# A change to a kernel

A Trainium2 kernel in Tile. Each change is traced through the code before it is run; then its result is given, and at the end why.

## The inputs

From the reference program:

~~~python
kernel_name = 'mk_flamingo_gated_d1_seqx_r2_7afba2'
~~~

The reference program's inputs, by name, type and shape:

~~~text
x: float32 [8, 512, 1024]
ctx_2048: float32 [8, 512, 1024]
mask_Bx1x2048_fk1: float32 [8, 1, 1024]
g_xattn: float32 [1]
g_ffn: float32 [1]
L0_xattn_Wq: float32 [512, 512]
L0_xattn_bq: float32 [512]
L0_xattn_Wk: float32 [512, 512]
L0_xattn_bk: float32 [512]
L0_xattn_Wv: float32 [512, 512]
L0_xattn_bv: float32 [512]
L0_ffn_input2: float32 [1024, 1024]
L0_ffn_scale: float32 []
L0_ffn_scale1: float32 []
~~~

## The kernel

This version passes the check below. Parts that the changes do not touch are left out, as marked.

~~~python
from contextlib import ExitStack
import concourse.bass as bass
import concourse.tile as tile
from concourse import mybir
from concourse.masks import make_identity
from concourse._compat import with_exitstack
F32 = mybir.dt.float32
FR = mybir.dt.float32r
BF = mybir.dt.bfloat16
I32 = mybir.dt.int32
AF = mybir.ActivationFunctionType
ALU = mybir.AluOpType
AX = mybir.AxisListType
PSUM = bass.MemoryType.PSUM
DRAM = bass.MemoryType.DRAM
NB, C, T, H, D = 8, 512, 1024, 16, 32
NG = 4
HG = 4
EPS = 1e-5
BIG = 1000.0
KS = 101
KM = 103
RND = 1.5 * 2.0 ** 20
QSUB = 2.0 ** -6
EARLY = (2, 1, 2, 1)
def n_early(b, g):
    return 0 if b == NB - 1 else EARLY[g]
def on_dve(n0, j, p):
    if n0 == 2:
        return j == 7
    if n0 == 1:
        return p == 1 and j in (4, 7)
    return j in (4, 7) or (p == 1 and j == 2)
@with_exitstack
def tile_gated_xattn_ffn(
    ctx: ExitStack,
    tc: tile.TileContext,
    x: bass.AP,
# ... lines 39 to 52 left out
):
    nc = tc.nc
    isq = 1.0 / (D ** 0.5)
    ET = mybir.EngineType
    ctx.enter_context(tc.manual_schedule(engines={ET.PE, ET.Activation, ET.DVE, ET.Pool}))
    const = ctx.enter_context(tc.tile_pool(name="const", bufs=1))
    dram = ctx.enter_context(tc.tile_pool(name="dram", bufs=1, space=DRAM))
    qhd = [dram.tile([C, T], F32, name=f"qh{b}") for b in range(NB)]
    qld = [dram.tile([C, T], F32, name=f"ql{b}") for b in range(NB)]
    khd = [dram.tile([C, T], F32, name=f"kh{b}") for b in range(NB)]
    kld = [dram.tile([C, T], F32, name=f"kl{b}") for b in range(NB)]
    vd = [dram.tile([T, C], F32, name=f"v{b}") for b in range(NB)]
    mqd = dram.tile([NB, 5, T], F32, name="mqd")
    mkd = dram.tile([NB, 7, T], F32, name="mkd")
    msd = [dram.tile([H, 2, T], F32, name=f"ms{b}") for b in range(NB)]
    rsd = [dram.tile([H, T], F32, name=f"rs{b}") for b in range(NB)]
    rid = [dram.tile([H, T], F32, name=f"ri{b}") for b in range(NB)]
    ident = const.tile([128, 128], F32, name="ident")
    make_identity(nc, ident)
    identb = const.tile([128, 128], BF, name="identb")
    nc.vector.tensor_copy(identb, ident)
    ones = const.tile([128, D], F32, name="ones")
    nc.vector.memset(ones, 1.0)
    nhalf = const.tile([128, 1], F32, name="nhalf")
    nc.vector.memset(nhalf, -0.5)
    def col(ap1, name):
        t = const.tile([128, 1], F32, name=name)
        nc.sync.dma_start(out=t, in_=ap1.partition_broadcast(128))
        return t
# ... lines 82 to 87 left out
    rsc = const.tile([128, 1], F32, name="rsc")
    nc.vector.reciprocal(rsc, sc)
    nc.vector.tensor_tensor(tf, tf, rsc, ALU.mult)
    rsc1 = const.tile([128, 1], F32, name="rsc1")
    nc.vector.reciprocal(rsc1, sc1)
    nc.vector.tensor_tensor(tf, tf, rsc1, ALU.mult)
    q2 = const.tile([128, T // 128, T], BF, name="q2")
    smc = const.tile([128, NB, T // 128], F32, name="smc")
    nc.sync.dma_start(out=smc, in_=mask.rearrange("b o (j p) -> p (b o) j", p=128))
    tm64 = const.tile([64, NB * 2, 32], F32, name="tm64")
# ... lines 98 to 102 left out
    nc.vector.tensor_scalar(tm64, tm64, tg[0:64], None, ALU.mult)
    def load_k(kt, b, h0, n):
        hs = khd[b][h0 * D:(h0 + n) * D, :].rearrange("(h d) t -> d h t", d=D)
        ls = kld[b][h0 * D:(h0 + n) * D, :].rearrange("(h d) t -> d h t", d=D)
        nc.sync.dma_start(out=kt[0:32, 0:n, :], in_=hs)
        nc.sync.dma_start(out=kt[32:64, 0:n, :], in_=hs)
        nc.sync.dma_start(out=kt[64:96, 0:n, :], in_=ls)
        nc.sync.dma_start(
            out=kt[96:103, 0:n, :], in_=mkd[b].unsqueeze(1).broadcast_to([7, n, T])
        )
    def load_q(qt, b, h0, n, t0, tn):
        hs = qhd[b][h0 * D:(h0 + n) * D, t0:t0 + tn].rearrange("(h d) t -> d h t", d=D)
        ls = qld[b][h0 * D:(h0 + n) * D, t0:t0 + tn].rearrange("(h d) t -> d h t", d=D)
        nc.sync.dma_start(out=qt[0:32, 0:n, :], in_=ls)
        nc.sync.dma_start(out=qt[32:64, 0:n, :], in_=hs)
        nc.sync.dma_start(out=qt[64:96, 0:n, :], in_=hs)
        nc.sync.dma_start(
            out=qt[96:101, 0:n, :],
            in_=mqd[b][:, t0:t0 + tn].unsqueeze(1).broadcast_to([5, n, tn]),
        )
    def quant0(y, t):
        nc.vector.tensor_scalar(
            t.bitcast(I32), y.bitcast(I32), 0x7F800000, None, ALU.bitwise_and
        )
        nc.vector.tensor_scalar(t, t, QSUB, RND, ALU.max, ALU.mult)
        nc.gpsimd.tensor_tensor(y, y, t, ALU.add)
    def quant1(y, t, q):
        nc.vector.tensor_tensor(q, y, t, ALU.subtract)
    with ExitStack() as actx:
        wp = actx.enter_context(tc.tile_pool(name="w", bufs=1))
        xraw = actx.enter_context(tc.tile_pool(name="xraw", bufs=2))
        craw = actx.enter_context(tc.tile_pool(name="craw", bufs=2))
        xcp = actx.enter_context(tc.tile_pool(name="xc", bufs=16))
        stg = actx.enter_context(tc.tile_pool(name="stg", bufs=2))
        tmp_ = actx.enter_context(tc.tile_pool(name="tmb", bufs=2))
        ekp = actx.enter_context(tc.tile_pool(name="ek", bufs=2))
        junk = actx.enter_context(tc.tile_pool(name="junk", bufs=2))
        sm = actx.enter_context(tc.tile_pool(name="sma", bufs=2))
        pp = actx.enter_context(tc.tile_pool(name="pp", bufs=3, space=PSUM))
        pq = actx.enter_context(tc.tile_pool(name="pq", bufs=2, space=PSUM))
# ... lines 143 to 147 left out
        def tm_load(b):
            t = tmp_.tile([128, T], F32, name="tmb")
            nc.sync.dma_start(out=t, in_=mask[b, 0].partition_broadcast(128))
            tmb[b] = t
        def prep_w(nm, w, s):
            hi = wp.tile([128, 4, C], FR, name=f"w{nm}h")
            lo = wp.tile([128, 4, C], FR, name=f"w{nm}l")
            for c in range(4):
                raw = stg.tile([128, C], F32, name="full")
# ... lines 157 to 164 left out
        def prep_bias(nm, bb, s):
            t = wp.tile([128, 4], F32, name=f"b{nm}c")
            nc.sync.dma_start(out=t, in_=bb.rearrange("(o p) -> p o", p=128))
            if s is not None:
                nc.vector.tensor_scalar(t, t, s, None, ALU.mult)
            bcol[nm] = t
        def px_load(b, c):
            xr = xraw.tile([128, T], F32, name="xr")
            nc.sync.dma_start(out=xr, in_=x[b, bass.ts(c, 128), :])
            xst[b, c] = [xr]
        def px1(b, c, h):
            if h == 0:
                xst[b, c].append(sm.tile([128, 2, 6], F32, name="bst"))
            xr, st = xst[b, c][0:2]
            nc.vector.bn_stats(st[:, h, :], xr[:, bass.ts(h, 512)])
        def px2(b, c):
            st = xst[b, c][1]
            mv = sm.tile([128, 2], F32, name="bmv")
            nc.vector.bn_aggr(mv, st.rearrange("p a b -> p (a b)"))
            w = sm.tile([128, 4], F32, name="bw")
# ... lines 185 to 195 left out
        def px3(b, c, h):
            xr, _, r, nb = xst[b, c]
            xs = xr[:, bass.ts(h, 512)]
            nc.scalar.activation(xs, xs, AF.Identity, bias=nb, scale=r)
        def px4(b, c, h):
            xs = xst[b, c][0][:, bass.ts(h, 512)]
            nc.gpsimd.tensor_tensor(xs, xs, tmb[b][:, bass.ts(h, 512)], ALU.mult)
        def px5(b, c, h):
            xs = xst[b, c][0][:, bass.ts(h, 512)]
            t = xcp.tile([128, 2, 512], FR, name="xc")
            nc.scalar.copy(t[:, 0, :], xs)
            xc["x", b, c, h] = t
        def px6(b, c, h):
            xs = xst[b, c][0][:, bass.ts(h, 512)]
            t = xc["x", b, c, h]
            nc.gpsimd.tensor_tensor(
                t[:, 1, :], xs, t[:, 0, :].bitcast(F32), ALU.subtract
            )
        cst = {}
        def pc1(b, c, h):
            cr = craw.tile([128, 512], F32, name="cr")
            nc.sync.dma_start(out=cr, in_=src[b, bass.ts(c, 128), bass.ts(h, 512)])
            cst[b, c, h] = cr
        def pc2(b, c, h):
            cr = cst[b, c, h]
            nc.gpsimd.tensor_tensor(cr, cr, tmb[b][:, bass.ts(h, 512)], ALU.mult)
        def pc3(b, c, h):
            t = xcp.tile([128, 2, 512], FR, name="xc")
            nc.scalar.copy(t[:, 0, :], cst[b, c, h])
            xc["c", b, c, h] = t
        def pc4(b, c, h):
            t = xc["c", b, c, h]
            nc.gpsimd.tensor_tensor(
                t[:, 1, :], cst[b, c, h], t[:, 0, :].bitcast(F32), ALU.subtract
            )
        def mask_rows():
            f = stg.tile([64, 4, 128], F32, name="full")
            m8 = f[:, 3, :]
            nc.sync.dma_start(out=m8, in_=mask.rearrange("b o (a c) -> (b o a) c", c=128))
            mr = ekp.tile([64, 12, 128], FR, name="ekt")
# ... lines 236 to 259 left out
        def q2a(k):
            w = ekp.tile([128, 2, T], F32, name="ekt")
            nc.sync.dma_start(out=w[:, 0, :], in_=in2[bass.ts(k, 128), :])
            nc.vector.tensor_scalar(w[:, 0, :], w[:, 0, :], sc1, None, ALU.mult)
            quant0(w[:, 0, :], w[:, 1, :])
            q2s[k] = w
        def q2b(k):
            quant1(q2s[k][:, 0, :], q2s[k][:, 1, :], q2[:, k, :])
        PASSES = ((0, 0), (0, 1), (1, 0))
        def chain_mm(ch, ps, n0, n1):
            kind, b, o, h = ch
            for n in range(n0, n1):
                wi, xi = PASSES[n // 4]
                c = n % 4
                if kind == "v":
                    lhsT = xc["c", b, c, h][:, xi, bass.ts(o, 128)]
                    rhs = wt["v"][wi][:, c, :]
                else:
                    lhsT = wt[kind][wi][:, c, bass.ts(o, 128)]
                    rhs = xc["x" if kind == "q" else "c", b, c, h][:, xi, :]
                nc.tensor.matmul(
                    out=ps, lhsT=lhsT, rhs=rhs, start=(n == 0), stop=(n == 11)
                )
        evs = {}
        def ev1(ch, ps):
            kind, b, o, h = ch
            full = stg.tile([128, 512], F32, name="full")
            evs[ch] = [full]
            if kind == "v":
                j = 4 * h + o
                nc.vector.scalar_tensor_tensor(
                    full, bvb, smc[:, b, j:j + 1], ps, ALU.mult, ALU.add
                )
                nc.sync.dma_start(out=vd[b][bass.ts(j, 128), :], in_=full)
            else:
                nc.vector.scalar_tensor_tensor(
                    full, tmb[b][:, bass.ts(h, 512)], bcol[kind][:, o:o + 1], ps,
                    ALU.mult, ALU.add,
                )
        def ev2(ch):
            hi = stg.tile([128, 512], FR, name="hi")
            nc.scalar.copy(hi, evs[ch][0])
            evs[ch].append(hi)
        def ev3(ch):
            kind, b, o, h = ch
            full, hi = evs.pop(ch)
            lo = stg.tile([128, 512], FR, name="lo")
            nc.gpsimd.tensor_tensor(lo, full, hi.bitcast(F32), ALU.subtract)
            dh, dl = (qhd, qld) if kind == "q" else (khd, kld)
            nc.sync.dma_start(
                out=dh[b][bass.ts(o, 128), bass.ts(h, 512)], in_=hi.bitcast(F32)
            )
            nc.sync.dma_start(
                out=dl[b][bass.ts(o, 128), bass.ts(h, 512)], in_=lo.bitcast(F32)
            )
        exq = []
        def early(b):
            ld, tiles = {}, []
            for g in range(NG):
                n = n_early(b, g)
                if n == 0:
                    continue
                box = {}
                def load(b=b, g=g, n=n, box=box):
                    kt = ekp.tile([KM, 2, T], F32, name="ekt")
                    load_k(kt, b, g * HG, n)
                    qt = ekp.tile([KS, 2, T], F32, name="eqt")
                    load_q(qt, b, g * HG, n, 0, T)
                    box["k"], box["q"] = kt, qt
                    box["st"] = sm.tile([128, 2, n, 8], F32, name="est")
                def tl(i, tt, b=b, g=g, n=n, box=box):
                    kt, qt, st = box["k"], box["q"], box["st"]
                    ps = pp.tile([128, T], F32, name="pp")
                    for h in range(2):
                        nc.tensor.matmul(
                            out=ps[:, bass.ts(h, 512)],
                            lhsT=qt[0:KS, i, bass.ts(tt, 128)].bitcast(FR),
                            rhs=kt[0:KS, i, bass.ts(h, 512)].bitcast(FR),
                            start=True,
                            stop=True,
                        )
                    nm = st[:, 0, i, tt:tt + 1]
                    nc.vector.tensor_reduce(nm, ps, AX.X, ALU.max, negate=True)
                    def ex():
                        jk = junk.tile([128, T], BF, name="jk")
                        nc.scalar.activation(
                            jk, ps, AF.Exp, bias=nm, accum_out=st[:, 1, i, tt:tt + 1]
                        )
                    exq.append(ex)
                def fin1(n=n, box=box):
                    st = box["st"]
                    tp = pp.tile([128, T], F32, name="pp")
                    for z in range(2):
                        nc.tensor.transpose(
                            tp[0:n * 8, bass.ts(z, 128)],
                            st[:, z].rearrange("p i t -> p (i t)"),
                            ident,
                        )
                    box["tp"] = tp
                def fin2(b=b, g=g, n=n, box=box):
                    tp, nr, h0 = box["tp"], n * 8, g * HG
                    me = sm.tile([16, 2, 128], FR, name="emh")
                    nc.vector.tensor_copy(me[0:nr, 0, :], tp[0:nr, 0:128])
                    nc.vector.tensor_tensor(
                        me[0:nr, 1, :], tp[0:nr, 0:128], me[0:nr, 0, :].bitcast(F32), ALU.subtract
                    )
                    rr = sm.tile([16, 128], F32, name="err")
                    nc.vector.tensor_copy(rr[0:nr], tp[0:nr, 128:256])
                    for i in range(n):
                        nc.sync.dma_start(
                            out=msd[b][h0 + i].rearrange("z (a c) -> a z c", c=128),
                            in_=me[bass.ts(i, 8)].bitcast(F32),
                        )
                    nc.sync.dma_start(
                        out=rsd[b][h0:h0 + n, :].rearrange("h (a c) -> (h a) c", c=128),
                        in_=rr[0:nr],
                    )
                k0 = len(tiles)
                ld.setdefault(max(0, k0 - 12), []).append(load)
                for i in range(n):
                    for tt in range(8):
                        tiles.append((lambda i=i, tt=tt, tl=tl: tl(i, tt), None))
                tiles[-1] = (tiles[-1][0], (fin1, fin2))
            return ld, tiles
        todo = {}
        def at(i, fn, *a):
            todo.setdefault(i, []).append((fn, a))
        def run(i):
            for fn, a in todo.pop(i, ()):
                fn(*a)
# ... lines 390 to 394 left out
        for c in range(4):
# ... lines 396 to 400 left out
            for f in (px3, px4, px5, px6):
                f(0, c, 0)
                f(0, c, 1)
        prep_w("k", wkT, None)
        prep_bias("k", bk, None)
        prep_w("v", wvT, None)
        bvb = wp.tile([128, C], F32, name="bvb")
        nc.sync.dma_start(out=bvb, in_=bv.partition_broadcast(128))
# ... lines 409 to 411 left out
        NSUB = 72
        for b in range(NB):
# ... lines 414 to 418 left out
            if b + 1 < NB:
                at(z + 6, tm_load, b + 1)
                for c in range(4):
                    y = z + 16 + 8 * c
# ... lines 423 to 435 left out
        for b in range(NB):
            chains = [("q", b, o, h) for h in range(2) for o in range(4)]
            for h in range(2):
                chains += [("k", b, o, h) for o in range(4)]
                chains += [("v", b, o, h) for o in range(4)]
            ld, tiles = early(b - 1) if b > 0 else ({}, [])
            nx = 0
            for f in ld.pop(0, ()):
                f()
            for i, ch in enumerate(chains):
                ps = pq.tile([128, 512], F32, name="pq")
                for k in range(3):
                    sub = b * NSUB + 3 * i + k
                    chain_mm(ch, ps, 4 * k, 4 * k + 4)
                    want = -(-(3 * i + k + 1) * len(tiles) // NSUB)
                    new = None
                    if nx < want:
                        for f in ld.pop(nx, ()):
                            f()
                        tiles[nx][0]()
                        at(sub + 1, exq.pop())
                        if tiles[nx][1] is not None:
                            f1, f2 = tiles[nx][1]
                            at(sub + 5, f1)
                            at(sub + 6, f2)
                        nx += 1
                    run(sub)
                at(sub + 1, ev1, ch, ps)
                if ch[0] != "v":
                    at(sub + 2, ev2, ch)
                    at(sub + 3, ev3, ch)
        for i in range(NB * NSUB, NB * NSUB + 12):
            run(i)
    kp = ctx.enter_context(tc.tile_pool(name="kst", bufs=2))
    qp_ = ctx.enter_context(tc.tile_pool(name="qst", bufs=3))
    vp = ctx.enter_context(tc.tile_pool(name="vp", bufs=9))
    pt = ctx.enter_context(tc.tile_pool(name="pt", bufs=8))
    ap_ = ctx.enter_context(tc.tile_pool(name="acc", bufs=2))
    tp_ = ctx.enter_context(tc.tile_pool(name="tail", bufs=1))
    xp = ctx.enter_context(tc.tile_pool(name="xp", bufs=2))
    op_ = ctx.enter_context(tc.tile_pool(name="ob", bufs=2))
    smb = ctx.enter_context(tc.tile_pool(name="smb", bufs=4))
    p_pre = ctx.enter_context(tc.tile_pool(name="p_pre", bufs=2, space=PSUM))
    p_qk = ctx.enter_context(tc.tile_pool(name="p_qk", bufs=2, space=PSUM))
    p_av = ctx.enter_context(tc.tile_pool(name="p_av", bufs=1, space=PSUM))
    p_m = ctx.enter_context(tc.tile_pool(name="p_m", bufs=1, space=PSUM))
    units = [(b, g, hf) for b in range(NB) for g in range(NG) for hf in range(2)]
    NU = len(units)
    NS = 8 * NU
    ktile = {}
    qtile = {}
    vt = {}
    xt = {}
    sched = {}
    def at(s, pos, fn):
        sched.setdefault((s, pos), []).append(fn)
    def run(s, pos):
        for fn in sched.pop((s, pos), ()):
            fn()
    def load_unit(u):
        b, g, hf = units[u]
        if hf == 0:
            kt = kp.tile([KM, HG, T], F32, name="kt")
            load_k(kt, b, g * HG, HG)
            ktile[b, g] = kt
        qt = qp_.tile([KM, HG, 512], F32, name="qt")
        load_q(qt, b, g * HG, HG, hf * 512, 512)
        n = n_early(b, g)
        if n:
            nc.sync.dma_start(
                out=qt[101:103, 0:n, :],
                in_=msd[b][g * HG:g * HG + n, :, bass.ts(hf, 512)].rearrange(
                    "h r t -> r h t"
                ),
            )
        qtile[u] = qt
    def load_x(b, g):
        t = xp.tile([128, T], F32, name="xt")
        nc.sync.dma_start(out=t, in_=x[b, bass.ts(g, 128), :])
        xt[b, g] = t
    def load_v(b, j):
        t = vp.tile([128, C], F32, name="vt")
        nc.sync.dma_start(out=t, in_=vd[b][bass.ts(j, 128), :])
        vt[b, j] = t
    def pre_atoms(u):
        b, g, hf = units[u]
        n0 = n_early(b, g)
        n = HG - n0
        box = {}
        def one(i, tt, sh):
            if "mx" not in box:
                box["mx"] = smb.tile([128, n, 4, 2], F32, name="mx")
            ps = p_pre.tile([128, 512], F32, name="ps_pre")
            nc.tensor.matmul(
                out=ps,
                lhsT=qtile[u][0:KS, n0 + i, bass.ts(tt, 128)].bitcast(FR),
                rhs=ktile[b, g][0:KS, n0 + i, bass.ts(sh, 512)].bitcast(FR),
                start=True,
                stop=True,
            )
            nc.vector.tensor_reduce(
                box["mx"][:, i, tt, sh:sh + 1], ps, AX.X, ALU.max
            )
        def fin0():
            nm = smb.tile([128, n, 4], F32, name="nm")
            nc.vector.tensor_reduce(nm, box["mx"], AX.X, ALU.max, negate=True)
            box["nm"] = nm
        def fin1():
            nr = n * 4
            tp = p_pre.tile([128, 512], F32, name="ps_pre")
            nc.tensor.transpose(
                tp[0:nr, 0:128], box["nm"].rearrange("p i t -> p (i t)"), ident
            )
            mh = smb.tile([16, 2, 128], FR, name="mh")
            nc.vector.tensor_copy(mh[0:nr, 0, :], tp[0:nr, 0:128])
            nc.vector.tensor_tensor(
                mh[0:nr, 1, :], tp[0:nr, 0:128], mh[0:nr, 0, :].bitcast(F32), ALU.subtract
            )
            for i in range(n):
                h = g * HG + n0 + i
                nc.sync.dma_start(
                    out=msd[b][h, :, bass.ts(hf, 512)].rearrange("z (a c) -> a z c", c=128),
                    in_=mh[bass.ts(i, 4)].bitcast(F32),
                )
            nc.sync.dma_start(
                out=qtile[u][101:103, n0:HG, :],
                in_=msd[b][g * HG + n0:(g + 1) * HG, :, bass.ts(hf, 512)].rearrange(
                    "h r t -> r h t"
                ),
            )
        atoms = [
            lambda i=i, tt=tt, sh=sh: one(i, tt, sh)
            for i in range(n) for tt in range(4) for sh in range(2)
        ]
        return atoms, fin0, fin1
    tails = {}
    bst = {}
    avs_ = {}
    accs = {}
    rcs = {}
    def av_out(u):
        t = op_.tile([128, 512], F32, name="av_sb")
        nc.scalar.copy(t, avs_[u])
        avs_[u] = t
    def sums0(u):
        b, g, hf = units[u]
        n0 = n_early(b, g)
        ps = p_m.tile([128, 512], F32, name="ps_m")
        for i in range(n0, HG):
            nc.tensor.matmul(
                out=ps[bass.ts(i, D), :],
                lhsT=ones,
                rhs=accs[u][:, i - n0, :],
                start=True,
                stop=True,
            )
        rcs[u] = ps
    def sums1(u):
        b, g, hf = units[u]
        n0 = n_early(b, g)
        hs = bass.ts(hf, 512)
        t = op_.tile([128, 512], F32, name="sm_sb")
        for lo, hi in (((0, 4),) if n0 == 0 else ((1, 2), (2, 4)) if n0 == 1 else ((2, 4),)):
            nc.scalar.copy(t[lo * D:hi * D, :], rcs[u][lo * D:hi * D, :])
        for i in range(n0, HG):
            nc.sync.dma_start(
                out=rsd[b][g * HG + i:g * HG + i + 1, hs], in_=t[i * D:i * D + 1, :]
            )
        r = smb.tile([64, 32], F32, name="r64")
        nc.sync.dma_start(
            out=r,
            in_=rsd[b][g * HG:(g + 1) * HG, hs].rearrange("h (a c) -> h a c", c=32),
        )
        rcs[u] = r
    def sums2(u):
        b, g, hf = units[u]
        r = rcs[u]
        nc.vector.reciprocal(r, r)
        nc.vector.tensor_tensor(r, r, tm64[:, 2 * b + hf, :], ALU.mult)
        nc.sync.dma_start(
            out=rid[b][g * HG:(g + 1) * HG, bass.ts(hf, 512)].rearrange(
                "h (a c) -> h a c", c=32
            ),
            in_=r,
        )
        rec = op_.tile([128, 512], F32, name="rec")
        for i in range(HG):
            nc.sync.dma_start(
                out=rec[bass.ts(i, D), :],
                in_=rid[b][g * HG + i, bass.ts(hf, 512)].partition_broadcast(D),
            )
        rcs[u] = rec
    def resid0(u):
        t = avs_[u]
        nc.vector.tensor_tensor(t, t, rcs[u], ALU.mult)
    def resid1(u):
        b, g, hf = units[u]
        xs = xt[b, g][:, bass.ts(hf, 512)]
        nc.vector.tensor_tensor(xs, xs, avs_[u], ALU.add)
    def stat(u):
        b, g, hf = units[u]
        if hf == 0:
            bst[b, g] = smb.tile([128, 2, 6], F32, name="st2")
        nc.vector.bn_stats(bst[b, g][:, hf, :], xt[b, g][:, bass.ts(hf, 512)])
    def ln2a(b, g):
        mv = smb.tile([128, 2], F32, name="mv2")
        nc.vector.bn_aggr(mv, bst[b, g].rearrange("p a b -> p (a b)"))
        w = smb.tile([128, 3], F32, name="w2")
        ve, r, u = (w[:, i:i + 1] for i in range(3))
        e = nc.gpsimd
        e.tensor_scalar(ve, mv[:, 1:2], EPS, None, ALU.add)
        e.tensor_tensor(r, ve, nhalf, ALU.pow)
        e.tensor_tensor(u, r, r, ALU.mult)
        e.tensor_tensor(u, u, ve, ALU.mult)
        e.tensor_scalar(u, u, -0.5, 1.5, ALU.mult, ALU.add)
        e.tensor_tensor(r, r, u, ALU.mult)
        e.tensor_tensor(r, r, sc, ALU.mult)
        tails[b, g] = [mv, r]
    def ln2b(b, g):
        mv, r = tails[b, g]
        y = tp_.tile([128, T], F32, name="y")
        nc.vector.tensor_scalar(y, xt[b, g], mv[:, 0:1], r, ALU.subtract, ALU.mult)
        tails[b, g] = [y]
    def ln2q(b, g, z):
        if z == 0:
            tails[b, g].append(tp_.tile([128, T], F32, name="yt"))
        y, t = tails[b, g]
        if z == 0:
            nc.vector.tensor_scalar(
                t.bitcast(I32), y.bitcast(I32), 0x7F800000, None, ALU.bitwise_and
            )
        elif z == 1:
            nc.vector.tensor_scalar(t, t, QSUB, RND, ALU.max, ALU.mult)
        else:
            nc.gpsimd.tensor_tensor(y, y, t, ALU.add)
    def ln2c(b, g):
        q1 = tp_.tile([128, T], BF, name="q1")
        quant1(*tails[b, g], q1)
        tails[b, g] = q1
    def trq(b, g, k0):
        q1 = tails[b, g][0] if k0 else tails[b, g]
        if k0 == 0:
            tails[b, g] = (q1, p_m.tile([128, T], BF, name="ps_m"))
        ps = tails[b, g][1]
        for k in range(k0, k0 + 4):
            nc.tensor.transpose(ps[:, bass.ts(k, 128)], q1[:, bass.ts(k, 128)], identb)
    def trc(b, g):
        q1T = tp_.tile([128, 8, 128], BF, name="q1T")
        nc.scalar.copy(q1T.rearrange("p a b -> p (a b)"), tails[b, g][1])
        tails[b, g] = [q1T, None]
    def ffn(b, g, nh, k0):
        if k0 == 0:
            tails[b, g][1] = p_m.tile([128, 512], F32, name="ps_m")
        q1T, ps = tails[b, g]
        for k in range(k0, k0 + 2):
            nc.tensor.matmul(
                out=ps,
                lhsT=q1T[:, k, :],
                rhs=q2[:, k, bass.ts(nh, 512)],
                start=(k == 0),
                stop=(k == 7),
            )
    def fin(b, g, nh):
        o = op_.tile([128, 512], F32, name="o")
        nc.vector.scalar_tensor_tensor(
            o, tails[b, g][1], tf, xt[b, g][:, bass.ts(nh, 512)], ALU.mult, ALU.add
        )
        nc.sync.dma_start(out=out[b, bass.ts(g, 128), bass.ts(nh, 512)], in_=o)
    load_unit(0)
    load_unit(1)
    load_x(0, 0)
    for j in range(8):
        load_v(0, j)
    for u in range(NU):
        b, g, hf = units[u]
        s0 = 8 * u
        e = s0 + 7
        atoms, f0, f1 = pre_atoms(u)
        if u == 0:
            for a in atoms:
                a()
            f0()
            f1()
        else:
            base = s0 - 12 if u > 1 else s0 - 8
            cnt = s0 - 4 - base
            for i, a in enumerate(atoms):
                k = i * cnt * 3 // len(atoms)
                at(base + k // 3, 1 + k % 3, a)
            at(base + cnt, 1, f0)
            at(base + cnt, 3, f1)
        if u + 2 < NU:
            at(s0, 0, lambda u=u: load_unit(u + 2))
        if hf == 0:
            at(s0 + 9, 0, lambda b=b, g=g: load_x(b, g))
        for d, pos, f in (
            (1, 4, av_out), (2, 3, sums0), (3, 2, sums1), (6, 1, sums2),
            (9, 1, resid0), (9, 2, resid1), (10, 1, stat),
        ):
            at(e + d, pos, lambda f=f, u=u: f(u))
        if hf == 1:
            p = (b, g)
            at(e + 10, 3, lambda p=p: ln2a(*p))
            at(e + 12, 1, lambda p=p: ln2b(*p))
            at(e + 12, 2, lambda p=p: ln2q(*p, 0))
            at(e + 12, 3, lambda p=p: ln2q(*p, 1))
            at(e + 12, 4, lambda p=p: ln2q(*p, 2))
            at(e + 14, 3, lambda p=p: ln2c(*p))
            at(e + 15, 2, lambda p=p: trq(*p, 0))
            at(e + 15, 3, lambda p=p: trq(*p, 4))
            at(e + 16, 1, lambda p=p: trc(*p))
            for nh in range(2):
                for k in range(4):
                    q = 3 * (e + 16) + 2 + 6 * nh + k
                    if nh == 1:
                        q += 9
                    at(q // 3, 1 + q % 3, lambda p=p, nh=nh, k=k: ffn(*p, nh, 2 * k))
                q = 3 * (e + 16) + 7 + 6 * nh + (9 if nh else 0)
                at(q // 3, 1 + q % 3, lambda p=p, nh=nh: fin(*p, nh))
    pend = None
    for s in range(NS + 32):
        u, j = divmod(s, 8)
        live = s < NS
        run(s, 0)
        new = None
        if live:
            b, g, hf = units[u]
            n0 = n_early(b, g)
            if j == 0:
                accs[u] = ap_.tile([128, HG - n0, 512], F32, name="acc")
                first = {}
            pts = []
        for p in range(2):
            if live:
                ps = p_qk.tile([128, 2, 512], F32, name="ps_qk")
                for i in range(2):
                    h = 2 * p + i
                    nc.tensor.matmul(
                        out=ps[:, i, :],
                        lhsT=ktile[b, g][0:KM, h, bass.ts(j, 128)].bitcast(FR),
                        rhs=qtile[u][0:KM, h, :].bitcast(FR),
                        start=True,
                        stop=True,
                    )
                P = pt.tile([128, 2, 512], F32, name="P")
                nc.scalar.activation(P, ps, AF.Exp)
                pts.append(P)
            run(s, 1 + p)
        def adds(j, pts, n0, acc, first):
            for p in range(2):
                lo = max(n0, 2 * p)
                hi = 2 * p + 2
                if lo >= hi:
                    continue
                dst = acc[:, lo - n0:hi - n0, :]
                sl = pts[p][:, lo - 2 * p:hi - 2 * p, :]
                if j == 0:
                    first[p] = sl
                    continue
                a = first[p] if j == 1 else dst
                e = nc.vector if on_dve(n0, j, p) else nc.gpsimd
                e.tensor_tensor(dst, a, sl, ALU.add)
        def av(j, pts, u, b, g):
            if j == 0:
                avs_[u] = p_av.tile([128, 512], F32, name="ps_av")
            for h in range(HG):
                nc.tensor.matmul(
                    out=avs_[u][bass.ts(h, D), :],
                    lhsT=vt[b, j][:, bass.ds((g * HG + h) * D, D)],
                    rhs=pts[h // 2][:, h % 2, :],
                    start=(j == 0),
                    stop=(j == 7),
                )
        if pend is not None:
            av(*pend[0])
            adds(*pend[1])
        pend = ((j, pts, u, b, g), (j, pts, n0, accs[u], first)) if live else None
        run(s, 3)
        run(s, 4)
        if live and g == NG - 1 and hf == 1 and b + 1 < NB and j > 0:
            load_v(b + 1, j - 1)
        if live and g == 0 and hf == 0 and b > 0 and j == 0:
            load_v(b, 7)
_INS = [
# ... lines 820 to 823 left out
_OUTS = [((8, 512, 1024), "float32")]
def kernel(**inputs):
# ... lines 826 to 832 left out
    for name in _INS:
        a = _np.asarray(inputs[name])
        if name in ("L0_xattn_Wq", "L0_xattn_Wk", "L0_xattn_Wv"):
            a = a.T
        a = _np.ascontiguousarray(a.reshape(1) if a.ndim == 0 else a)
        arrays[f"in_{name}_dram"] = a
        args.append(nc.dram_tensor(f"in_{name}_dram", a.shape, _mybir.dt.from_np(a.dtype), kind="ExternalInput").ap())
    for i, (shape, dtype) in enumerate(_OUTS):
        dt = _mybir.dt.from_np(_np.dtype(dtype))
        args.append(nc.dram_tensor(f"out_{i}_dram", shape, dt, kind="ExternalOutput").ap())
    with _tile.TileContext(nc) as tc:
        tile_gated_xattn_ffn(tc, *args)
    r = _run(nc, [arrays], core_ids=[0])
    got = tuple(r.results[0][f"out_{i}_dram"] for i in range(len(_OUTS)))
    return got[0]
~~~

## The check

Each version is built for the chip and then run in the instruction-level simulator with its race detector on. The run must end, and the outputs must be finite and agree with the reference within bounds. A version can fail by a data race, a semaphore race, a deadlock, NaN or inf, wrong values, a read of memory that it has not written, or a refusal by the build. The simulator fills memory that was never written with NaN and refuses most reads of bytes that still belong to an earlier tile. Tile gives a tile its slot at its first write; tiles of one tag take their slots in the order in which the code first writes them, while other ready work may be reordered; a deadlock over slots is found when the kernel is built.

## Change 1, to the kernel above

~~~diff
--- before.py
+++ after.py
@@ -22,15 +22,15 @@
 KM = 103
 RND = 1.5 * 2.0 ** 20
 QSUB = 2.0 ** -6
-EARLY = (2, 1, 2, 1)
-def n_early(b, g):
-    return 0 if b == NB - 1 else EARLY[g]
-def on_dve(n0, j, p):
-    if n0 == 2:
-        return j == 7
-    if n0 == 1:
-        return p == 1 and j in (4, 7)
-    return j in (4, 7) or (p == 1 and j == 2)
+EARLY = (4, 2, 0, 0)
+def early_tiles(b, i):
+    return 0 if b == NB - 1 else EARLY[i]
+def late_heads(b):
+    return [i for i in range(HG) if early_tiles(b, i) < 4]
+def add_on_dve(b, j, p):
+    if b == NB - 1:
+        return j in (1, 2) or (p == 0 and j == 3)
+    return p == 1 and j in (1, 2)
 @with_exitstack
 def tile_gated_xattn_ffn(
     ctx: ExitStack,
@@ -315,19 +315,24 @@
         exq = []
         def early(b):
             ld, tiles = {}, []
+            heads = [i for i in range(HG) if early_tiles(b, i) > 0]
+            cols = [
+                (i, 4 * hf + t)
+                for i in heads for hf in range(2) for t in range(early_tiles(b, i))
+            ]
+            nr = len(cols)
             for g in range(NG):
-                n = n_early(b, g)
-                if n == 0:
+                if nr == 0:
                     continue
                 box = {}
-                def load(b=b, g=g, n=n, box=box):
+                def load(g=g, box=box):
                     kt = ekp.tile([KM, 2, T], F32, name="ekt")
-                    load_k(kt, b, g * HG, n)
+                    load_k(kt, b, g * HG, len(heads))
                     qt = ekp.tile([KS, 2, T], F32, name="eqt")
-                    load_q(qt, b, g * HG, n, 0, T)
+                    load_q(qt, b, g * HG, len(heads), 0, T)
                     box["k"], box["q"] = kt, qt
-                    box["st"] = sm.tile([128, 2, n, 8], F32, name="est")
-                def tl(i, tt, b=b, g=g, n=n, box=box):
+                    box["st"] = sm.tile([128, 2, nr], F32, name="est")
+                def tl(n, i, tt, box=box):
                     kt, qt, st = box["k"], box["q"], box["st"]
                     ps = pp.tile([128, T], F32, name="pp")
                     for h in range(2):
@@ -338,47 +343,48 @@
                             start=True,
                             stop=True,
                         )
-                    nm = st[:, 0, i, tt:tt + 1]
+                    nm = st[:, 0, n:n + 1]
                     nc.vector.tensor_reduce(nm, ps, AX.X, ALU.max, negate=True)
                     def ex():
                         jk = junk.tile([128, T], BF, name="jk")
                         nc.scalar.activation(
-                            jk, ps, AF.Exp, bias=nm, accum_out=st[:, 1, i, tt:tt + 1]
+                            jk, ps, AF.Exp, bias=nm, accum_out=st[:, 1, n:n + 1]
                         )
                     exq.append(ex)
-                def fin1(n=n, box=box):
-                    st = box["st"]
+                def fin1(box=box):
                     tp = pp.tile([128, T], F32, name="pp")
                     for z in range(2):
                         nc.tensor.transpose(
-                            tp[0:n * 8, bass.ts(z, 128)],
-                            st[:, z].rearrange("p i t -> p (i t)"),
-                            ident,
+                            tp[0:nr, bass.ts(z, 128)], box["st"][:, z, :], ident
                         )
                     box["tp"] = tp
-                def fin2(b=b, g=g, n=n, box=box):
-                    tp, nr, h0 = box["tp"], n * 8, g * HG
-                    me = sm.tile([16, 2, 128], FR, name="emh")
+                def fin2(g=g, box=box):
+                    tp = box["tp"]
+                    me = sm.tile([16, 3, 128], FR, name="emh")
                     nc.vector.tensor_copy(me[0:nr, 0, :], tp[0:nr, 0:128])
                     nc.vector.tensor_tensor(
                         me[0:nr, 1, :], tp[0:nr, 0:128], me[0:nr, 0, :].bitcast(F32), ALU.subtract
                     )
-                    rr = sm.tile([16, 128], F32, name="err")
-                    nc.vector.tensor_copy(rr[0:nr], tp[0:nr, 128:256])
-                    for i in range(n):
-                        nc.sync.dma_start(
-                            out=msd[b][h0 + i].rearrange("z (a c) -> a z c", c=128),
-                            in_=me[bass.ts(i, 8)].bitcast(F32),
-                        )
-                    nc.sync.dma_start(
-                        out=rsd[b][h0:h0 + n, :].rearrange("h (a c) -> (h a) c", c=128),
-                        in_=rr[0:nr],
-                    )
-                k0 = len(tiles)
-                ld.setdefault(max(0, k0 - 12), []).append(load)
-                for i in range(n):
-                    for tt in range(8):
-                        tiles.append((lambda i=i, tt=tt, tl=tl: tl(i, tt), None))
+                    me = me.bitcast(F32)
+                    nc.vector.tensor_copy(me[0:nr, 2, :], tp[0:nr, 128:256])
+                    r = 0
+                    for i in heads:
+                        h = g * HG + i
+                        n = early_tiles(b, i)
+                        for hf in range(2):
+                            t = slice(512 * hf, 512 * hf + 128 * n)
+                            nc.sync.dma_start(
+                                out=msd[b][h, :, t].rearrange("z (a c) -> a z c", c=128),
+                                in_=me[r:r + n, 0:2, :],
+                            )
+                            nc.sync.dma_start(
+                                out=rsd[b][h, t].rearrange("(a c) -> a c", c=128),
+                                in_=me[r:r + n, 2, :],
+                            )
+                            r += n
+                ld.setdefault(max(0, len(tiles) - nr + 2), []).append(load)
+                for n, (i, tt) in enumerate(cols):
+                    tiles.append((lambda n=n, i=i, tt=tt, tl=tl: tl(n, i, tt), None))
                 tiles[-1] = (tiles[-1][0], (fin1, fin2))
             return ld, tiles
         todo = {}
@@ -419,7 +425,7 @@
             if b + 1 < NB:
                 at(z + 6, tm_load, b + 1)
                 for c in range(4):
-                    y = z + 16 + 8 * c
+                    y = z + 16 + 10 * c
                     at(y - 8, px_load, b + 1, c)
                     for h in range(2):
                         for d, f in ((0, px1), (6, px3), (8, px4), (11, px5), (13, px6)):
@@ -474,7 +480,7 @@
     tp_ = ctx.enter_context(tc.tile_pool(name="tail", bufs=1))
     xp = ctx.enter_context(tc.tile_pool(name="xp", bufs=2))
     op_ = ctx.enter_context(tc.tile_pool(name="ob", bufs=2))
-    smb = ctx.enter_context(tc.tile_pool(name="smb", bufs=4))
+    smb = ctx.enter_context(tc.tile_pool(name="smb", bufs=3))
     p_pre = ctx.enter_context(tc.tile_pool(name="p_pre", bufs=2, space=PSUM))
     p_qk = ctx.enter_context(tc.tile_pool(name="p_qk", bufs=2, space=PSUM))
     p_av = ctx.enter_context(tc.tile_pool(name="p_av", bufs=1, space=PSUM))
@@ -500,14 +506,6 @@
             ktile[b, g] = kt
         qt = qp_.tile([KM, HG, 512], F32, name="qt")
         load_q(qt, b, g * HG, HG, hf * 512, 512)
-        n = n_early(b, g)
-        if n:
-            nc.sync.dma_start(
-                out=qt[101:103, 0:n, :],
-                in_=msd[b][g * HG:g * HG + n, :, bass.ts(hf, 512)].rearrange(
-                    "h r t -> r h t"
-                ),
-            )
         qtile[u] = qt
     def load_x(b, g):
         t = xp.tile([128, T], F32, name="xt")
@@ -519,55 +517,58 @@
         vt[b, j] = t
     def pre_atoms(u):
         b, g, hf = units[u]
-        n0 = n_early(b, g)
-        n = HG - n0
+        late = late_heads(b)
+        cols = [(i, t) for i in late for t in range(early_tiles(b, i), 4)]
+        nr = len(cols)
         box = {}
-        def one(i, tt, sh):
+        def one(n, i, tt, sh):
             if "mx" not in box:
-                box["mx"] = smb.tile([128, n, 4, 2], F32, name="mx")
+                box["mx"] = smb.tile([128, nr, 2], F32, name="mx")
             ps = p_pre.tile([128, 512], F32, name="ps_pre")
             nc.tensor.matmul(
                 out=ps,
-                lhsT=qtile[u][0:KS, n0 + i, bass.ts(tt, 128)].bitcast(FR),
-                rhs=ktile[b, g][0:KS, n0 + i, bass.ts(sh, 512)].bitcast(FR),
+                lhsT=qtile[u][0:KS, i, bass.ts(tt, 128)].bitcast(FR),
+                rhs=ktile[b, g][0:KS, i, bass.ts(sh, 512)].bitcast(FR),
                 start=True,
                 stop=True,
             )
-            nc.vector.tensor_reduce(
-                box["mx"][:, i, tt, sh:sh + 1], ps, AX.X, ALU.max
-            )
+            nc.vector.tensor_reduce(box["mx"][:, n, sh:sh + 1], ps, AX.X, ALU.max)
         def fin0():
-            nm = smb.tile([128, n, 4], F32, name="nm")
+            nm = smb.tile([128, nr], F32, name="nm")
             nc.vector.tensor_reduce(nm, box["mx"], AX.X, ALU.max, negate=True)
             box["nm"] = nm
         def fin1():
-            nr = n * 4
             tp = p_pre.tile([128, 512], F32, name="ps_pre")
-            nc.tensor.transpose(
-                tp[0:nr, 0:128], box["nm"].rearrange("p i t -> p (i t)"), ident
-            )
+            nc.tensor.transpose(tp[0:nr, 0:128], box["nm"], ident)
+            box["tp"] = tp
+        def fin2():
+            tp = box["tp"]
             mh = smb.tile([16, 2, 128], FR, name="mh")
             nc.vector.tensor_copy(mh[0:nr, 0, :], tp[0:nr, 0:128])
             nc.vector.tensor_tensor(
                 mh[0:nr, 1, :], tp[0:nr, 0:128], mh[0:nr, 0, :].bitcast(F32), ALU.subtract
             )
-            for i in range(n):
-                h = g * HG + n0 + i
+            r = 0
+            for i in late:
+                n = 4 - early_tiles(b, i)
                 nc.sync.dma_start(
-                    out=msd[b][h, :, bass.ts(hf, 512)].rearrange("z (a c) -> a z c", c=128),
-                    in_=mh[bass.ts(i, 4)].bitcast(F32),
+                    out=msd[b][g * HG + i, :, 512 * (hf + 1) - 128 * n:512 * (hf + 1)].rearrange(
+                        "z (a c) -> a z c", c=128
+                    ),
+                    in_=mh[r:r + n].bitcast(F32),
                 )
+                r += n
             nc.sync.dma_start(
-                out=qtile[u][101:103, n0:HG, :],
-                in_=msd[b][g * HG + n0:(g + 1) * HG, :, bass.ts(hf, 512)].rearrange(
+                out=qtile[u][101:103, :, :],
+                in_=msd[b][g * HG:(g + 1) * HG, :, bass.ts(hf, 512)].rearrange(
                     "h r t -> r h t"
                 ),
             )
         atoms = [
-            lambda i=i, tt=tt, sh=sh: one(i, tt, sh)
-            for i in range(n) for tt in range(4) for sh in range(2)
+            lambda n=n, i=i, tt=tt, sh=sh: one(n, i, tt, sh)
+            for n, (i, tt) in enumerate(cols) for sh in range(2)
         ]
-        return atoms, fin0, fin1
+        return atoms, fin0, fin1, fin2
     tails = {}
     bst = {}
     avs_ = {}
@@ -579,28 +580,35 @@
         avs_[u] = t
     def sums0(u):
         b, g, hf = units[u]
-        n0 = n_early(b, g)
         ps = p_m.tile([128, 512], F32, name="ps_m")
-        for i in range(n0, HG):
+        for i in late_heads(b):
+            c0 = 128 * early_tiles(b, i)
             nc.tensor.matmul(
-                out=ps[bass.ts(i, D), :],
+                out=ps[bass.ts(i, D), c0:],
                 lhsT=ones,
-                rhs=accs[u][:, i - n0, :],
+                rhs=accs[u][:, i, c0:],
                 start=True,
                 stop=True,
             )
         rcs[u] = ps
     def sums1(u):
         b, g, hf = units[u]
-        n0 = n_early(b, g)
+        t = op_.tile([128, 512], F32, name="sm_sb")
+        late = late_heads(b)
+        if len(late) == HG:
+            nc.scalar.copy(t, rcs[u])
+        else:
+            c0 = 128 * early_tiles(b, 1)
+            nc.scalar.copy(t[D:2 * D, c0:], rcs[u][D:2 * D, c0:])
+            nc.scalar.copy(t[2 * D:, :], rcs[u][2 * D:, :])
+        for i in late:
+            c0 = 128 * early_tiles(b, i)
+            h = g * HG + i
+            nc.sync.dma_start(
+                out=rsd[b][h:h + 1, 512 * hf + c0:512 * (hf + 1)],
+                in_=t[i * D:i * D + 1, c0:],
+            )
         hs = bass.ts(hf, 512)
-        t = op_.tile([128, 512], F32, name="sm_sb")
-        for lo, hi in (((0, 4),) if n0 == 0 else ((1, 2), (2, 4)) if n0 == 1 else ((2, 4),)):
-            nc.scalar.copy(t[lo * D:hi * D, :], rcs[u][lo * D:hi * D, :])
-        for i in range(n0, HG):
-            nc.sync.dma_start(
-                out=rsd[b][g * HG + i:g * HG + i + 1, hs], in_=t[i * D:i * D + 1, :]
-            )
         r = smb.tile([64, 32], F32, name="r64")
         nc.sync.dma_start(
             out=r,
@@ -710,12 +718,13 @@
         b, g, hf = units[u]
         s0 = 8 * u
         e = s0 + 7
-        atoms, f0, f1 = pre_atoms(u)
+        atoms, f0, f1, f2 = pre_atoms(u)
         if u == 0:
             for a in atoms:
                 a()
             f0()
             f1()
+            f2()
         else:
             base = s0 - 12 if u > 1 else s0 - 8
             cnt = s0 - 4 - base
@@ -724,34 +733,31 @@
                 at(base + k // 3, 1 + k % 3, a)
             at(base + cnt, 1, f0)
             at(base + cnt, 3, f1)
+            at(base + cnt + 1, 1, f2)
         if u + 2 < NU:
             at(s0, 0, lambda u=u: load_unit(u + 2))
         if hf == 0:
-            at(s0 + 9, 0, lambda b=b, g=g: load_x(b, g))
+            at(s0 + 12, 0, lambda b=b, g=g: load_x(b, g))
         for d, pos, f in (
-            (1, 4, av_out), (2, 3, sums0), (3, 2, sums1), (6, 1, sums2),
-            (9, 1, resid0), (9, 2, resid1), (10, 1, stat),
+            (1, 4, av_out), (4, 3, sums0), (5, 2, sums1), (8, 4, sums2),
+            (12, 1, resid0), (12, 3, resid1), (13, 2, stat),
         ):
             at(e + d, pos, lambda f=f, u=u: f(u))
         if hf == 1:
             p = (b, g)
-            at(e + 10, 3, lambda p=p: ln2a(*p))
-            at(e + 12, 1, lambda p=p: ln2b(*p))
-            at(e + 12, 2, lambda p=p: ln2q(*p, 0))
-            at(e + 12, 3, lambda p=p: ln2q(*p, 1))
-            at(e + 12, 4, lambda p=p: ln2q(*p, 2))
-            at(e + 14, 3, lambda p=p: ln2c(*p))
-            at(e + 15, 2, lambda p=p: trq(*p, 0))
-            at(e + 15, 3, lambda p=p: trq(*p, 4))
-            at(e + 16, 1, lambda p=p: trc(*p))
-            for nh in range(2):
+            at(e + 13, 4, lambda p=p: ln2a(*p))
+            at(e + 15, 1, lambda p=p: ln2b(*p))
+            at(e + 15, 3, lambda p=p: ln2q(*p, 0))
+            at(e + 16, 2, lambda p=p: ln2q(*p, 1))
+            at(e + 16, 4, lambda p=p: ln2q(*p, 2))
+            at(e + 19, 2, lambda p=p: ln2c(*p))
+            at(e + 20, 2, lambda p=p: trq(*p, 0))
+            at(e + 20, 3, lambda p=p: trq(*p, 4))
+            at(e + 21, 1, lambda p=p: trc(*p))
+            for nh, q in ((0, 3 * (e + 21) + 2), (1, 3 * (e + 23) + 1)):
                 for k in range(4):
-                    q = 3 * (e + 16) + 2 + 6 * nh + k
-                    if nh == 1:
-                        q += 9
-                    at(q // 3, 1 + q % 3, lambda p=p, nh=nh, k=k: ffn(*p, nh, 2 * k))
-                q = 3 * (e + 16) + 7 + 6 * nh + (9 if nh else 0)
-                at(q // 3, 1 + q % 3, lambda p=p, nh=nh: fin(*p, nh))
+                    at((q + k) // 3, 1 + (q + k) % 3, lambda p=p, nh=nh, k=k: ffn(*p, nh, 2 * k))
+                at((q + 4) // 3, 1 + (q + 4) % 3, lambda p=p, nh=nh: fin(*p, nh))
     pend = None
     for s in range(NS + 32):
         u, j = divmod(s, 8)
@@ -760,9 +766,8 @@
         new = None
         if live:
             b, g, hf = units[u]
-            n0 = n_early(b, g)
             if j == 0:
-                accs[u] = ap_.tile([128, HG - n0, 512], F32, name="acc")
+                accs[u] = ap_.tile([128, HG, 512], F32, name="acc")
                 first = {}
             pts = []
         for p in range(2):
@@ -781,19 +786,20 @@
                 nc.scalar.activation(P, ps, AF.Exp)
                 pts.append(P)
             run(s, 1 + p)
-        def adds(j, pts, n0, acc, first):
+        def adds(j, pts, b, acc, first):
             for p in range(2):
-                lo = max(n0, 2 * p)
-                hi = 2 * p + 2
-                if lo >= hi:
+                late = [i for i in (2 * p, 2 * p + 1) if early_tiles(b, i) < 4]
+                if not late:
                     continue
-                dst = acc[:, lo - n0:hi - n0, :]
-                sl = pts[p][:, lo - 2 * p:hi - 2 * p, :]
+                lo, hi = late[0], 2 * p + 2
+                c0 = 128 * max(early_tiles(b, i) for i in late)
+                dst = acc[:, lo:hi, c0:]
+                sl = pts[p][:, lo - 2 * p:hi - 2 * p, c0:]
                 if j == 0:
                     first[p] = sl
                     continue
                 a = first[p] if j == 1 else dst
-                e = nc.vector if on_dve(n0, j, p) else nc.gpsimd
+                e = nc.vector if add_on_dve(b, j, p) else nc.gpsimd
                 e.tensor_tensor(dst, a, sl, ALU.add)
         def av(j, pts, u, b, g):
             if j == 0:
@@ -809,7 +815,7 @@
         if pend is not None:
             av(*pend[0])
             adds(*pend[1])
-        pend = ((j, pts, u, b, g), (j, pts, n0, accs[u], first)) if live else None
+        pend = ((j, pts, u, b, g), (j, pts, b, accs[u], first)) if live else None
         run(s, 3)
         run(s, 4)
         if live and g == NG - 1 and hf == 1 and b + 1 < NB and j > 0:
~~~

### Trace

1. Hunks in order.
- Constants: `EARLY = (4, 2, 0, 0)` now counts early query tiles per half by head; `late_heads` and `add_on_dve` are new.
- `early`: 12 columns per group; tiles `ekt`, `eqt`, `est`, `pp`, `emh` (now three planes, `err` gone); new load points; DMAs into `msd` and `rsd`.
- x preparation: spacing 8 becomes 10 (tags `xr`, `xc`, `bst`).
- `smb` bufs 4 to 3.
- `load_unit` loses its `msd` load.
- `pre_atoms`: new columns, and `fin1` splits into `fin1` and `fin2` (tag `ps_pre`).
- `sums0`/`sums1`: column offset `c0`; tags `ps_m`, `sm_sb`, `r64`.
- Scheduling: f2 is added; sums and tail move later (tag `ps_m`, one buffer; also `av_sb`, `rec`, `xt`).
- Main loop: `acc` always has four heads; `adds` has column offsets.

2. `early`: do columns and rows agree? `cols` is head 0 with tt 0..7, then head 1 with tt 0, 1, 4, 5, so `nr` = 12. In `fin2`, r goes 0–3 (head 0, half 0), 4–7 (half 1), 8–9 (head 1, half 0), 10–11. `t = slice(512 * hf, 512 * hf + 128 * n)` gives 0:512, 512:1024, 0:256, 512:768. These agree. `me` has 16 rows, of which 12 are used. Plane 2 is copied from `tp[0:nr, 128:256]` before its DMA reads it. `heads` is [0, 1], so index `i` matches the two loaded heads. Everything read was written.

3. `ekt` slots: loads come at tile indices 0, 2, 14, 26. Group 0 ends at tile 11, so the load at 14 finds a slot already past its last reader. Group 1 ends at 23, so the load at 26 does too. The old points (0, 4, 12, 28) were tighter. The `q2a` schedule, which shares this tag, is in left-out lines, so nothing is concluded from it.

4. x spacing: the last y is z+46, so the printed offset 13 reaches z+59, inside 72 subs; the h offset is left out. q chains free the old x tiles by sub 23, and `px5` starts at y+11 = z+27 or later. `xr` reuse is looser than before. No fault appears in the printed part.

5. `pre_atoms`: for b < 7, late is [1, 2, 3] and cols number 2+4+4 = 10, giving 20 atoms; for b = 7 there are 16 columns, which fit `mh`'s 16 rows. For head 1, n = 2 writes columns 256:512 of the half and early wrote 0:256; head 0's 512 are all early. The whole-half DMA into `qtile[u][101:103, :, :]` therefore covers bytes written for every head, and replaces the load removed from `load_unit`. f2 is at s0-3 and the first use is at s0.

6. `ps_pre` has two buffers and `tp` now lives from (s0-4, 3) to (s0-3, 1). An atom of u+1 shares (s0-4, 3). That atom takes the other slot and its reduce directly follows. The DVE reaches f2 without waiting on a later PE instruction.

7. `smb` with three buffers: `mx` lives 8 steps out of an 8-step spacing, `r64` from e+5 to e+8, `st2` and `w2` come once per 16 steps. At most two of a tag are live, so three are enough.

8. `adds` and `sums0`: for b < 7, p = 0 has late = [1], lo = 1, c0 = 256, so `acc[:, 1:2, 256:]` is written; p = 1 writes heads 2–3 in full. `sums0` reads head 1 from 256 and heads 2, 3 from 0. `sums1` copies exactly the PSUM columns written: partitions 32–63 from 256, and 64–127. `acc` of u lives until e+4, `acc` of u+2 is first written at e+11: two buffers serve.

9. `av_sb` lives from e+1 to e+12; the next two are allocated at e+9 and e+17. `rec` lives e+8 to e+12. Tail tiles `y`, `yt`, `q1`, `q1T` have one buffer and a 16-step period, and each ends within it. `xt` for g+2 loads at s0+44 against the last `fin` at s0+39. None of these overlap beyond their buffers.

10. `ps_m`: `p_m` has `bufs=1`, and `sums0`, `trq` and `ffn` all take tag `ps_m`. Do their lifetimes overlap? With unit u having hf = 1 and end e:
- `trq(*p, 0)` at (e+20, 2) writes the transpose tile first; `trq(*p, 4)` at (e+20, 3); its reader `trc` at (e+21, 1).
- `sums0` of unit u+2, whose end is e+16, is at (e+16+4, 3) = (e+20, 3); its reader `sums1` at (e+21, 2).

In numbers: u = 1, e = 15, `trq` at (35, 2) and (35, 3), `trc` at (36, 1). Unit 3 ends at 31, so its `sums0` is also at (35, 3). Unit 1's entries are appended first, so `trq(4)` precedes `sums0(3)` there. `sums0(3)` thus wants the only slot while `trq`'s tile holds it until `trc`.

11. Does that merely stall? `trc` is `nc.scalar.copy(...)`, emitted by `run(s, 1 + p)` with p = 0 in step 36. Before that call, the step emits the p = 0 QK matmuls and `nc.scalar.activation(P, ps, AF.Exp)`. PE and Activation are both in `tc.manual_schedule(engines={ET.PE, ET.Activation, ET.DVE, ET.Pool})`, whose name and the careful position lists indicate that each keeps code order; TensorE matmuls also run in program order, according to the Trainium skill's TensorE page. PE order: `trq`, `sums0(3)`, QK of step 36. ACT order: exp of step 36 (p = 0), then `trc`. `sums0(3)` waits for `trc`; `trc` stands behind that exp; that exp waits for QK of step 36; QK stands behind `sums0(3)`. The cycle closes.

12. Did the earlier schedule have this? There `trq` was at e+15, the first `ffn` finished at (e+18, 2), `sums0(u+2)` took (e+18, 3) to (e+19, 2), and the second `ffn` began at (e+21, 3). Those were disjoint. The new `ffn` at (e+21, 3) to (e+24, 3) is clear of `sums1` at (e+21, 2) and of the next `sums0` at e+28; only the `trq` window overlaps. `p_m` cannot get a second slot: PSUM use is 2 + 4 + 1 + 1 = 8 banks.

13. Weighing: the arithmetic, rows and columns close, and space shrinks slightly. The one fault is the wait cycle on the single `ps_m` slot at step 35. It recurs for every hf = 1 unit whose u+3 exists and is met at build time, before any values. It would dissolve if Tile were free to move the QK matmuls ahead of `sums0` on PE, which the manual schedule argues against. The forecast is a deadlock over slots.

Verdict before the run: it deadlocks (chance of passing: 8 in 100).

### Result

The version deadlocked.

~~~text
DeadlockException: Deadlock detected!
Tile xt_9525 (needed by I-9526, InstDMACopy from kernel.py::512) is waiting for a slot of tag 'xt' (without tag= or offset=, a tile's tag is its name) of pool 'xp' (bufs=2); all of that tag's slots are held by xt_8537, xt_9004.
Tile vt_10020 (needed by I-10021, InstDMACopy from kernel.py::516) is waiting for a slot of tag 'vt' (without tag= or offset=, a tile's tag is its name) of pool 'vp' (bufs=9); all of that tag's slots are held by vt_8109, vt_8111, vt_8113, vt_8115, vt_8117, vt_8119, vt_8121, vt_8123, vt_9993.
Tile ps_m_9264 (needed by I-9265, InstMatmult from kernel.py::586) is waiting for a slot of tag 'ps_m' (without tag= or offset=, a tile's tag is its name) of pool 'p_m' (bufs=1); all of that tag's slots are held by ps_m_9245.
Tile qt_9418 (needed by I-9419, InstDMACopy from kernel.py::116) is waiting for a slot of tag 'qt' (without tag= or offset=, a tile's tag is its name) of pool 'qst' (bufs=3); all of that tag's slots are held by qt_8666, qt_8897, qt_9150.
Tile kt_9666 (needed by I-9667, InstDMACopy from kernel.py::107) is waiting for a slot of tag 'kt' (without tag= or offset=, a tile's tag is its name) of pool 'kst' (bufs=2); all of that tag's slots are held by kt_8661, kt_9145.
If the tiles on a line above must be live at the same time, raise bufs= for their tag or give some of them another tag.
  line 849, in kernel: with _tile.TileContext(nc) as tc:
~~~

## Trying a fix

Steps 10 and 11 found this fault: `ps_m_9264`, wanted by the `InstMatmult` I-9265 of `sums0`, waits for the only `p_m` slot, held by `trq`'s `ps_m_9245`. Moving the transpose before that `sums0` leaves the later sums spacing as the change set it.

~~~diff
--- before.py
+++ after.py
@@ -752,7 +752,7 @@
             at(e + 16, 4, lambda p=p: ln2q(*p, 2))
             at(e + 19, 2, lambda p=p: ln2c(*p))
-            at(e + 20, 2, lambda p=p: trq(*p, 0))
-            at(e + 20, 3, lambda p=p: trq(*p, 4))
-            at(e + 21, 1, lambda p=p: trc(*p))
+            at(e + 19, 3, lambda p=p: trq(*p, 0))
+            at(e + 19, 4, lambda p=p: trq(*p, 4))
+            at(e + 20, 1, lambda p=p: trc(*p))
             for nh, q in ((0, 3 * (e + 21) + 2), (1, 3 * (e + 23) + 1)):
                 for k in range(4):
~~~

The transpose tile now lives from (e+19, 3) to (e+20, 1), after `ln2c` at (e+19, 2) and before `sums0` at (e+20, 3). The sums end at (e+21, 2), before `ffn` at (e+21, 3); the next `sums0` is at e+28. No space is added. The xt, vt, qt and kt lines look like followers of the stall. A numerical or race fault hidden behind the deadlock remains the main risk. Chance of passing: 88 in 100.

The patched version passed the check.

The run confirms that moving the three calls clears the slot deadlock, and the check found no second fault behind it; the patched version was not run on a chip. The patch cures the fault for the check. It gives up the whole step between `ln2c` and the first `trq`. By the printed positions `sums0` at (e+3, 3) with `sums1` at (e+4, 1) would also clear the slot; no run tested that.

## Why change 1 failed

With `bufs=1`, one slot serves every tile of the tag `ps_m`, so a new owner must not stand, on an in-order engine, ahead of work that the old owner's last read needs. The rule comes from the code and the message. Before the change the single buffer was already there, but `sums0` at (e+18, 3) followed the first `fin` at (e+18, 2), and its `sums1` preceded the second `ffn` at (e+21, 3).

On a chip. The build stops while the instructions are being ordered, so no program exists and nothing reaches a chip.

The trace in hindsight. Steps 10 and 11 decided it. Recounted, the earlier windows of step 12 and the eight PSUM banks hold. Step 3 is too broad in calling the old load points tighter: the old load at 12 came before group 0's last tile at 15, but the old load at 28 came five tiles after group 1's end at 23, against three for the new load at 26. The forecast does not rest on that remark.

Step 11 inferred from the name `manual_schedule` that engines keep code order; step 13 left that open, and the deadlock supports the inference. Steps 3 and 4 set aside left-out scheduling lines and drew no fault from them.

To carry over. When a change moves software-pipeline stages whose tiles share the slots of one tag, in SBUF or in PSUM, lay out each tile's first write and last read in code positions across neighbouring units. If a new tile's first write falls while earlier tiles still hold every slot, follow the engine orders to see whether the last read that would free one depends on work queued behind the write.
